# Expert-tile stage: residual and index columns staged through a GpSimd copy so row buffers recycle earlier, with a longer peeled prologue and start-up DMAs split over two queues

A Trainium2 kernel in raw Bass, reviewed for correctness before it was run.

## The reference

~~~python
import numpy as np
import jax
import jax.numpy as jnp
def _softmax(x, axis=-1):
    return jax.nn.softmax(x, axis=axis)
def _gelu(x):
    return jax.nn.gelu(x, approximate=True)
def _silu(x):
    return jax.nn.silu(x)
def _sigmoid(x):
    return jax.nn.sigmoid(x)
def _layernorm(x, axis=-1, eps=1e-05):
    m = jnp.mean(x, axis=axis, keepdims=True)
    v = jnp.var(x, axis=axis, keepdims=True)
    return (x - m) / jnp.sqrt(v + eps)
def _scatter_add(tgt, idx, src, axis=0):
    return tgt.at[idx].add(src)
def _segment_sum(src, seg, n):
    return jax.ops.segment_sum(src, seg, n)
kernel_name = 'mk_seq_postln_d1_jaxref_r8_d09752'
def setup_inputs(seed: int=0):
    np.random.seed(seed)
    _w = jnp.asarray
    def _L0_attn_setup():
        import jax, jax.numpy as jnp
        import numpy as np
        D_MODEL = 128
        N_HEADS = 16
        N_KV = 4
        HEAD_DIM = D_MODEL // N_HEADS
        SEQ = 256
        BATCH = 2
        CAP = 50.0
        EPS = 1e-05
        THETA = 10000.0
        def _rms_norm(x, eps=EPS):
            return x * jax.lax.rsqrt(jnp.mean(jnp.square(x), axis=-1, keepdims=True) + eps)
        def _rope_cos_sin(seq_len, head_dim, theta=THETA):
            inv_freq = 1.0 / theta ** (jnp.arange(0, head_dim, 2, dtype=jnp.float32) / head_dim)
            freqs = jnp.arange(seq_len, dtype=jnp.float32)[:, None] * inv_freq[None, :]
            return (jnp.cos(freqs)[None, :, None, :], jnp.sin(freqs)[None, :, None, :])
        def _apply_rope(x, cos, sin):
            d = x.shape[-1] // 2
            x1, x2 = (x[..., :d], x[..., d:])
            return jnp.concatenate([x1 * cos - x2 * sin, x2 * cos + x1 * sin], axis=-1).astype(x.dtype)
        key = jax.random.key(seed)
        ks = jax.random.split(key, 5)
        s = 0.02
        return {'x': jax.random.normal(ks[0], (BATCH, SEQ, D_MODEL), dtype=jnp.float32), 'w_q': jax.random.normal(ks[1], (D_MODEL, N_HEADS * HEAD_DIM), dtype=jnp.float32) * s, 'w_k': jax.random.normal(ks[2], (D_MODEL, N_KV * HEAD_DIM), dtype=jnp.float32) * s, 'w_v': jax.random.normal(ks[3], (D_MODEL, N_KV * HEAD_DIM), dtype=jnp.float32) * s, 'w_o': jax.random.normal(ks[4], (N_HEADS * HEAD_DIM, D_MODEL), dtype=jnp.float32) * s}
    _L0_attn_in = _L0_attn_setup()
    def _L0_ffn_setup():
        import jax, jax.numpy as jnp
        import numpy as np
        B, S, H, NH, E, F = (4, 128, 128, 16, 8, 512)
        D = H // NH
        EPS = 1e-05
        def _layernorm(x, g, b):
            mu = jnp.mean(x, axis=-1, keepdims=True)
            var = jnp.var(x, axis=-1, keepdims=True)
            return (x - mu) * jax.lax.rsqrt(var + EPS) * g + b
        key = jax.random.key(seed)
        ks = jax.random.split(key, 16)
        s = 0.02
        return {'x': jax.random.normal(ks[0], (B, S, H), jnp.float32), 'ln1_g': jnp.ones((H,), jnp.float32), 'ln1_b': jnp.zeros((H,), jnp.float32), 'ln2_g': jnp.ones((H,), jnp.float32), 'ln2_b': jnp.zeros((H,), jnp.float32), 'wq': jax.random.normal(ks[1], (H, H), jnp.float32) * s, 'bq': jnp.zeros((H,), jnp.float32), 'wk': jax.random.normal(ks[2], (H, H), jnp.float32) * s, 'bk': jnp.zeros((H,), jnp.float32), 'wv': jax.random.normal(ks[3], (H, H), jnp.float32) * s, 'bv': jnp.zeros((H,), jnp.float32), 'wo': jax.random.normal(ks[4], (H, H), jnp.float32) * s, 'bo': jnp.zeros((H,), jnp.float32), 'gate_w': jax.random.normal(ks[5], (H, E), jnp.float32) * s, 'gate_b': jnp.zeros((E,), jnp.float32), 'w1': jax.random.normal(ks[6], (E, H, F), jnp.float32) * s, 'b1': jnp.zeros((E, F), jnp.float32), 'w2': jax.random.normal(ks[7], (E, F, H), jnp.float32) * s, 'b2': jnp.zeros((E, H), jnp.float32)}
    _L0_ffn_in = _L0_ffn_setup()
    _d = {'L0_attn_x': _L0_attn_in['x'], 'L0_attn_w_q': _L0_attn_in['w_q'], 'L0_attn_w_k': _L0_attn_in['w_k'], 'L0_attn_w_v': _L0_attn_in['w_v'], 'L0_attn_w_o': _L0_attn_in['w_o'], 'L0_ffn_ln1_g': _L0_ffn_in['ln1_g'], 'L0_ffn_ln1_b': _L0_ffn_in['ln1_b'], 'L0_ffn_ln2_g': _L0_ffn_in['ln2_g'], 'L0_ffn_ln2_b': _L0_ffn_in['ln2_b'], 'L0_ffn_wq': _L0_ffn_in['wq'], 'L0_ffn_bq': _L0_ffn_in['bq'], 'L0_ffn_wk': _L0_ffn_in['wk'], 'L0_ffn_bk': _L0_ffn_in['bk'], 'L0_ffn_wv': _L0_ffn_in['wv'], 'L0_ffn_bv': _L0_ffn_in['bv'], 'L0_ffn_wo': _L0_ffn_in['wo'], 'L0_ffn_bo': _L0_ffn_in['bo'], 'L0_ffn_gate_w': _L0_ffn_in['gate_w'], 'L0_ffn_gate_b': _L0_ffn_in['gate_b'], 'L0_ffn_w1': _L0_ffn_in['w1'], 'L0_ffn_b1': _L0_ffn_in['b1'], 'L0_ffn_w2': _L0_ffn_in['w2'], 'L0_ffn_b2': _L0_ffn_in['b2']}
    _x0 = _d['L0_attn_x']
    _d['L0_attn_x'] = jax.random.normal(jax.random.fold_in(jax.random.key(seed), 1), (16, 256, 128), dtype=_x0.dtype)
    del _x0
    return _d
def reference(L0_attn_x, L0_attn_w_q, L0_attn_w_k, L0_attn_w_v, L0_attn_w_o, L0_ffn_ln1_g, L0_ffn_ln1_b, L0_ffn_ln2_g, L0_ffn_ln2_b, L0_ffn_wq, L0_ffn_bq, L0_ffn_wk, L0_ffn_bk, L0_ffn_wv, L0_ffn_bv, L0_ffn_wo, L0_ffn_bo, L0_ffn_gate_w, L0_ffn_gate_b, L0_ffn_w1, L0_ffn_b1, L0_ffn_w2, L0_ffn_b2):
    def _L0_attn_ref(x, w_q, w_k, w_v, w_o):
        import jax, jax.numpy as jnp
        import numpy as np
        D_MODEL = 128
        N_HEADS = 16
        N_KV = 4
        HEAD_DIM = D_MODEL // N_HEADS
        SEQ = 256
        BATCH = 2
        CAP = 50.0
        EPS = 1e-05
        THETA = 10000.0
        def _rms_norm(x, eps=EPS):
            return x * jax.lax.rsqrt(jnp.mean(jnp.square(x), axis=-1, keepdims=True) + eps)
        def _rope_cos_sin(seq_len, head_dim, theta=THETA):
            inv_freq = 1.0 / theta ** (jnp.arange(0, head_dim, 2, dtype=jnp.float32) / head_dim)
            freqs = jnp.arange(seq_len, dtype=jnp.float32)[:, None] * inv_freq[None, :]
            return (jnp.cos(freqs)[None, :, None, :], jnp.sin(freqs)[None, :, None, :])
        def _apply_rope(x, cos, sin):
            d = x.shape[-1] // 2
            x1, x2 = (x[..., :d], x[..., d:])
            return jnp.concatenate([x1 * cos - x2 * sin, x2 * cos + x1 * sin], axis=-1).astype(x.dtype)
        B, S, _ = x.shape
        q = (x @ w_q).reshape(B, S, N_HEADS, HEAD_DIM)
        k = (x @ w_k).reshape(B, S, N_KV, HEAD_DIM)
        v = (x @ w_v).reshape(B, S, N_KV, HEAD_DIM)
        q = _rms_norm(q)
        k = _rms_norm(k)
        cos, sin = _rope_cos_sin(S, HEAD_DIM)
        q = _apply_rope(q, cos, sin)
        k = _apply_rope(k, cos, sin)
        rep = N_HEADS // N_KV
        k = jnp.repeat(k, rep, axis=2)
        v = jnp.repeat(v, rep, axis=2)
        scores = jnp.einsum('bqhd,bkhd->bhqk', q, k) / np.sqrt(HEAD_DIM).astype(np.float32)
        scores = jnp.tanh(scores.astype(jnp.float32) / CAP) * CAP
        causal = jnp.tril(jnp.ones((S, S), dtype=bool))
        scores = jnp.where(causal[None, None], scores, -jnp.inf)
        probs = jax.nn.softmax(scores, axis=-1)
        y = jnp.einsum('bhqk,bkhd->bqhd', probs, v).reshape(B, S, N_HEADS * HEAD_DIM)
        return y @ w_o
    def _L0_ffn_ref(x, ln1_g, ln1_b, ln2_g, ln2_b, wq, bq, wk, bk, wv, bv, wo, bo, gate_w, gate_b, w1, b1, w2, b2):
        import jax, jax.numpy as jnp
        import numpy as np
        B, S, H, NH, E, F = (4, 128, 128, 16, 8, 512)
        D = H // NH
        EPS = 1e-05
        def _layernorm(x, g, b):
            mu = jnp.mean(x, axis=-1, keepdims=True)
            var = jnp.var(x, axis=-1, keepdims=True)
            return (x - mu) * jax.lax.rsqrt(var + EPS) * g + b
        b, s, h = x.shape
        hn = _layernorm(x, ln1_g, ln1_b)
        q = (hn @ wq + bq).reshape(b, s, NH, D).transpose(0, 2, 1, 3)
        k = (hn @ wk + bk).reshape(b, s, NH, D).transpose(0, 2, 1, 3)
        v = (hn @ wv + bv).reshape(b, s, NH, D).transpose(0, 2, 1, 3)
        scores = jnp.einsum('bhqd,bhkd->bhqk', q, k) / jnp.sqrt(jnp.float32(D))
        attn = jax.nn.softmax(scores, axis=-1)
        o = jnp.einsum('bhqk,bhkd->bhqd', attn, v)
        o = o.transpose(0, 2, 1, 3).reshape(b, s, h)
        x = x + (o @ wo + bo)
        hn2 = _layernorm(x, ln2_g, ln2_b).reshape(-1, h)
        logits = hn2 @ gate_w + gate_b
        idx = jnp.argmax(logits, axis=-1)
        mid = jax.nn.relu(jnp.einsum('th,ehf->etf', hn2, w1) + b1[:, None, :])
        y = jnp.einsum('etf,efh->eth', mid, w2) + b2[:, None, :]
        moe = y[idx, jnp.arange(hn2.shape[0])]
        return x + moe.reshape(b, s, h)
    x = L0_attn_x
    x = _layernorm(x + _L0_attn_ref(x, L0_attn_w_q, L0_attn_w_k, L0_attn_w_v, L0_attn_w_o), axis=-1)
    x = _layernorm(x + _L0_ffn_ref(x, L0_ffn_ln1_g, L0_ffn_ln1_b, L0_ffn_ln2_g, L0_ffn_ln2_b, L0_ffn_wq, L0_ffn_bq, L0_ffn_wk, L0_ffn_bk, L0_ffn_wv, L0_ffn_bv, L0_ffn_wo, L0_ffn_bo, L0_ffn_gate_w, L0_ffn_gate_b, L0_ffn_w1, L0_ffn_b1, L0_ffn_w2, L0_ffn_b2), axis=-1)
    return x
_drawn_inputs = setup_inputs
def setup_inputs(seed=0):
    import zlib
    import numpy as np
    out = dict(_drawn_inputs(seed))
    spreads = {'L0_ffn_ln1_g': (1.0, 0.6),
     'L0_ffn_ln1_b': (0.0, 0.8),
     'L0_ffn_ln2_g': (1.0, 0.2),
     'L0_ffn_ln2_b': (0.0, 0.391),
     'L0_ffn_bq': (0.0, 0.8),
     'L0_ffn_bk': (0.0, 0.8),
     'L0_ffn_bv': (0.0, 0.491),
     'L0_ffn_bo': (0.0, 0.1),
     'L0_ffn_gate_b': (0.0, 0.1),
     'L0_ffn_b1': (0.0, 0.533),
     'L0_ffn_b2': (0.0, 0.1)}
    factors = {'L0_attn_w_q': 6.578,
     'L0_attn_w_k': 6.326,
     'L0_attn_w_v': 4.774,
     'L0_attn_w_o': 4.71,
     'L0_ffn_wq': 8.0,
     'L0_ffn_wk': 8.0,
     'L0_ffn_wv': 7.735,
     'L0_ffn_wo': 3.617}
    for name, (base, spread) in spreads.items():
        noise = np.random.default_rng([zlib.crc32(name.encode()), seed]).standard_normal(out[name].shape)
        drawn = base * np.exp(spread * noise) if base else spread * noise
        out[name] = jnp.asarray(drawn.astype(out[name].dtype))
    for name, factor in factors.items():
        out[name] = (out[name] * factor).astype(out[name].dtype)
    return out
~~~

## The kernel before

This version passed the check below.

Parts that the change does not touch are left out, as marked.

~~~python
from contextlib import ExitStack
import numpy as np
import concourse.bass as bass
from concourse import mybir
ALU = mybir.AluOpType
ACT = mybir.ActivationFunctionType
F32 = mybir.dt.float32
F16 = mybir.dt.float16
I32 = mybir.dt.int32
X = mybir.AxisListType.X
P = 128
B, S, D = 16, 256, 128
NH, NKV, HD = 16, 4, 8
G = NH // 4
T = S // P
E, FF = 8, 512
FC = FF // P
CAP = 50.0
EPS = 1e-5
ISQ = 1.0 / np.sqrt(np.float32(HD))
MS = 64.0
HQ = T * NH
HK = T * NKV
HA = HQ + HK
TOK = B * S
REGION = TOK + P
SLOTS = -(-(TOK // P + E - 1) // 4) * 4
IDLE = SLOTS - TOK // P
ROWS = E * REGION + IDLE * P
ROW = 264
NCONST = dict(revexp=2 * E, base=E, ids=4, part=1, steps=E * (TOK // P), upto=E * E, slot=SLOTS * E,
              slotrow=SLOTS, half=HA)
def constants():
# ... lines 34 to 44 left out
    small = dict(
        revexp=rows(np.tile(E - e, 2)),
# ... lines 47 to 49 left out
        steps=rows(np.tile(np.arange(TOK // P) * P, (E, 1))),
# ... lines 51 to 74 left out
class Steps:
    def __init__(self, sem, names):
        self.sem, self.names = sem, names.split()
    def upto(self, n, name):
        return n.times(len(self.names), self.names.index(name) + 1)
def wait_value(eng, sem, v, apart):
    if not isinstance(v, int) or v > 0:
        if apart is not None and not isinstance(v, int):
            v = eng.to_reg(v)
            eng.wait_ge(apart, 1)
        eng.wait_ge(sem, v)
def wait(eng, steps, n, name, apart=None):
    wait_value(eng, steps.sem, steps.upto(n, name), apart)
def wait_turn(eng, sem, n, buffers, each, apart=None):
    wait_value(eng, sem, n.i * (n.scale // buffers * each) + (n.off // buffers + 1) * each, apart)
def post_ln_block(nc, x, w_q, w_k, w_v, w_o, ln1_g, ln1_b, ln2_g, ln2_b, wq, bq, wk, bk, wv, bv, wo, bo,
                  gate_w, gate_b, w1, b1, w2, b2, c_rope, c_square, c_small, out):
    with ExitStack() as ctx:
        def sb(name, shape, dt=F32):
            return ctx.enter_context(nc.sbuf_tensor(name, shape, dt))
        def psum(name, shape, dt=F32):
            return ctx.enter_context(nc.psum_tensor(name, shape, dt))
        def sem(name):
            return ctx.enter_context(nc.semaphore(name))
        def steps(name, names):
            return Steps(sem(name), names)
        routed = nc.dram_tensor("routed_rows", (ROWS, ROW), F32).ap()
# ... lines 102 to 188 left out
        csum = sb("csum", [P, E])
        jump = sb("jump", [P, E])
        slote = sb("slote", [P, SLOTS])
        slotr = sb("slotr", [P, SLOTS])
        slots = sb("slots", [P, 2, SLOTS], I32)
        padf = sb("padf", [P, E])
        padpos = sb("padpos", [P, E], I32)
        padrow = sb("padrow", [P, ROW])
        room = p1[:].rearrange("p u s -> p (u s)")
        taken = [0]
        def tile(n, width):
            o = taken[0]
            taken[0] += n * width
            return room[:, o:o + n * width].rearrange("p (n w) -> p n w", n=n)
        t_row, t_y = tile(4, ROW), tile(4, D)
        t_hT, t_z = tile(2, P), tile(2, D)
        t_mid, t_midT = tile(2, FF), tile(2, FF)
        full, below = tile(E, TOK // P), tile(E, E)
        passed, pjump = tile(SLOTS, E), tile(SLOTS, E)
        t_st = sb("t_st", [P, 2, 6])
        t_mv = sb("t_mv", [P, 2, 2])
        t_ve = sb("t_ve", [P, 2, 1])
        t_rs = sb("t_rs", [P, 2, 1])
        t_idx = sb("t_idx", [P, 4], I32)
        ps_hT = [scores1[:, 512 * j:512 * j + P] for j in range(2)]
        ps_up = [scores2[:, 512 * j:512 * j + FF] for j in range(2)]
        ps_mT = [prep1[:], prep2[:]]
        ps_down = [out1[:, 0:D], out2[:, 0:D]]
        o = 0
        const = {}
        for k, n in NCONST.items():
# ... lines 220 to 222 left out
        prep1h, prep2h = prep1[:].bitcast(F16), prep2[:].bitcast(F16)
        consts_in, weights_in, experts_in = sem("consts_in"), sem("weights_in"), sem("experts_in")
        v_setup, p_setup, idle_rows = sem("v_setup"), sem("p_setup"), sem("idle_rows")
        x_in = [sem("x_in0"), sem("x_in1")]
        xr_in = [sem("xr_in0"), sem("xr_in1")]
# ... lines 228 to 241 left out
        MAXES = " ".join(f"max{j}" for j in range(4 * G))
# ... lines 243 to 248 left out
        e_t = steps("e_t", " ".join(f"sc{j}" for j in range(8)))
        e_s = steps("e_s", " ".join(f"exp{j}" for j in range(8)))
        f_t = steps("f_t", "pv0 pv1 ob0 ob1 oT y hT gate rank")
        f_s = steps("f_s", "pv0 pv1 oT hT")
        f_v = steps("f_v", "rec0 o0 rec1 o1 x2 st mv sum ve xh id lg top eq rev top2 hot rb0 rb1 place posf pos")
        f_p = steps("f_p", "x1b rstd")
        r_v = steps("r_v", "padf pad cnt full ntile below csum jump passed e pjump r row e7 es")
        pads_out = sem("pads_out")
        tile_in = [sem(f"tile_in{j}") for j in range(4)]
        hT_t, up_t, mT_t, down_t = (steps(f"{k}_t", "x") for k in ("hT", "up", "mT", "down"))
        hT_s, relu_s = steps("hT_s", "x"), steps("relu_s", "x")
        up_v = steps("up_v", "x")
        z_v = steps("z_v", "z zb st mv ve idx")
        y_v = steps("y_v", "y")
        rstd_p = steps("rstd_p", "x")
        y_out = [sem(f"y_out{j}") for j in range(4)]
        x_d = x.rearrange("b s d -> (b s) d")
        out_d = out.rearrange("b s d -> (b s) d")
        LOADS = [(ident[:], c_square), (rope[:].rearrange("p a b -> p (a b)"), c_rope), (small[:], c_small)]
        WEIGHTS = [
            *[(w_qkv1[:, 32 * g:32 * g + 32].rearrange("p (i e) -> p i e", i=4),
               w_q.rearrange("d (i g e) -> d g i e", i=4, g=G)[:, g]) for g in range(G)],
            (w_qkv1[:, D:D + 32], w_k), (w_qkv1[:, D + 32:D + 64], w_v),
            (w_qkv2[:, 0:D], wq), (w_qkv2[:, D:2 * D], wk), (w_qkv2[:, 2 * D:3 * D], wv), (w_out2[:], wo),
            (w_gate[:], gate_w),
        ] + [(w_out1[32 * g + 8 * i:32 * g + 8 * i + 8, :], w_o[(4 * i + g) * 8:(4 * i + g) * 8 + 8, :])
             for g in range(G) for i in range(4)] + [
            (ln_cols[:, j:j + 1], v.rearrange("(d a) -> d a", a=1)) for j, v in enumerate((ln1_g, ln1_b, ln2_g, ln2_b))
        ] + [
            (dst, v.rearrange("(a d) -> a d", a=1).broadcast_to([P, v.shape[0]]))
            for dst, v in ((b_qkv2[:, 0:D], bq), (b_qkv2[:, D:2 * D], bk), (b_qkv2[:, 2 * D:3 * D], bv),
                           (b_out2[:], bo), (b_gate[:, 0, :], gate_b), (b_gate[:, 1, :], gate_b))
        ]
        EXPERTS = [
# ... lines 283 to 287 left out
        V_SETUP, P_SETUP = 8, 4
        BATCH_AHEAD = dict(a_load=5, a_xT=4, a_qkv=4, a_split=4, a_qT=4, a_kT=4, c_load=3, b_unit=3, c_pv0=3,
# ... lines 290 to 292 left out
        MOST_AHEAD, LEAST_AHEAD = max(BATCH_AHEAD.values()), min(BATCH_AHEAD.values())
        ORDER = """a_load c_load b_unit0 f_pv1 c_pv1 d_xT a_xT
# ... lines 295 to 307 left out
        SEQ = [(k, BATCH_AHEAD[k] if k in BATCH_AHEAD else BATCH_AHEAD[k.rstrip("0123456789")]) for k in ORDER]
        def pipeline(eng, parts):
            def iteration(n):
                for name, ahead in SEQ:
# ... lines 312 to 316 left out
            for k in range(-MOST_AHEAD, 2):
                iteration(At(2, 0, k))
            pairs = (B - MOST_AHEAD) // 2
            with eng.Fori(1, pairs) as i:
                for c in range(2):
                    iteration(At(2, i, c))
            for k in range(2 * pairs, B - LEAST_AHEAD):
                iteration(At(2, 0, k))
        TILE_SEQ = [("hT", 1), ("up", 0), ("mT", -1), ("down", -2), ("y", -3)]
        def experts(eng, parts):
            def slot(n):
                for name, ahead in TILE_SEQ:
                    at = n + ahead
                    if name in parts and (not at.plain or 0 <= at.off < SLOTS):
                        parts[name](at, at.off % 4)
            for k in range(-1, 4):
                slot(At(4, 0, k))
            with eng.Fori(1, SLOTS // 4 - 1) as i:
                for c in range(4):
                    slot(At(4, i, c))
            for k in range(SLOTS - 4, SLOTS + 3):
                slot(At(4, 0, k))
        UNITS1 = [(0, (0,)), (0, (1,)), (1, (0, 1)), (0, (2,)), (0, (3,)), (1, (2, 3))]
        block = ctx.enter_context(nc.Block())
        @block.sync
        def _(sp):
            for dst, src in LOADS:
                sp.dma_start(dst, src).then_inc(consts_in, 16)
            def a_load(n, par):
                wait(sp, a_t, n - 2, "xT", apart=v_setup)
                sp.dma_start(xs[:, par], x_d[bass.ds(n.times(S), S), :].rearrange("(t p) d -> p t d", p=P)
                             ).then_inc(x_in[par], 16)
            def c_load(n, par):
                wait(sp, c_v, n - 2, "res", apart=v_setup)
                sp.dma_start(xr[:, par], x_d[bass.ds(n.times(S), S), :].rearrange("(t p) d -> p t d", p=P)
                             ).then_inc(xr_in[par], 16)
            def d_kT(n, par):
                wait(sp, d_s, n, "kc", apart=v_setup)
                wait(sp, e_t, n - 2, "sc7", apart=v_setup)
                for i in range(4):
                    sp.dma_start(km2[32 * i:32 * i + 32, par, :, i, :], kc2[32 * i:32 * i + 32, :, :]
                                 ).then_inc(km_in[par], 16)
            def d_m(n, par):
                wait(sp, d_s, n, "mT", apart=v_setup)
                for i in range(4):
                    sp.dma_start(qs2[32 * i + 24:32 * i + 25, par, :, :], mT2[4 * i:4 * i + 4, :]
                                 ).then_inc(m_in[par], 16)
            for dst, src in WEIGHTS:
                sp.dma_start(dst, src).then_inc(weights_in, 16)
            for dst, src in EXPERTS:
                sp.dma_start(dst, src).then_inc(experts_in, 16)
            sp.wait_ge(v_setup, V_SETUP)
            sp.wait_ge(p_setup, P_SETUP)
            for j in range(IDLE):
                sp.dma_start(routed[E * REGION + j * P:E * REGION + (j + 1) * P, :], padrow[:, :]
                             ).then_inc(idle_rows, 16)
            pipeline(sp, dict(a_load=a_load, c_load=c_load, d_kT=d_kT, d_m=d_m))
            for j in range(2):
                sp.wait_ge(rows_out[j], 16 * T * B // 2)
            sp.wait_ge(pads_out, 16 * E)
            sp.wait_ge(idle_rows, 16 * IDLE)
            plan = At(1, 0, 0)
            wait(sp, r_v, plan, "es", apart=v_setup)
            def load_tile(s, q):
                wait(sp, z_v, s - 4, "idx", apart=v_setup)
                at = sp.value_load(slots[0:1, 1, bass.ds(s.times(1), 1)], min_val=0, max_val=ROWS - P)
                sp.dma_start(t_row[:, q, :], routed[bass.ds(at, P), :]).then_inc(tile_in[q], 16)
            for q in range(4):
                load_tile(At(4, 0, q), q)
            with sp.Fori(1, SLOTS // 4) as i:
                for q in range(4):
                    load_tile(At(4, i, q), q)
            for q in range(4):
                sp.wait_ge(y_out[q], 16 * (SLOTS // 4))
        @block.tensor
        def _(pe):
            pe.wait_ge(consts_in, 16 * len(LOADS))
            pe.wait_ge(weights_in, 16 * len(WEIGHTS))
            pe.wait_ge(v_setup, V_SETUP)
            pe.wait_ge(p_setup, P_SETUP)
            def a_xT(n, par):
                wait_turn(pe, x_in[par], n, 2, 16)
# ... lines 399 to 498 left out
            def d_qT(n, par):
                wait(pe, d_p, n, "stack")
                turn_stack(0)
            def d_kT(n, par):
                wait(pe, d_s, n, "qs")
                turn_stack(HQ)
            def d_max(n, par, j):
# ... lines 506 to 514 left out
                nc.tensor.matmul((prep2, prep1)[j % 2][:], qs2[:, par, g, t * P:(t + 1) * P],
                                 km2[:, par, g, 2 * k:2 * k + 2, :].rearrange("p i s -> p (i s)"),
                                 start=True, stop=True).then_inc(d_t.sem, 1)
            def d_m(n, par):
                wait(pe, d_v, n, "nm")
                for t in range(T):
# ... lines 521 to 564 left out
            def f_gate(n, par):
                wait(pe, f_s, n, "hT")
                for t in range(T):
                    mm = nc.tensor.matmul(out2[:, t * E:(t + 1) * E], h2T[:, t * P:(t + 1) * P], w_gate[:],
# ... lines 569 to 576 left out
            pipeline(pe, dict(a_xT=a_xT, a_qkv=a_qkv, a_qT=a_qT, a_kT=a_kT, b_unit=b_unit, c_pv=c_pv, c_ob=c_ob,
                              c_oT=c_oT, c_y=c_y, d_xT=d_xT, d_qkv=d_qkv, d_qT=d_qT, d_kT=d_kT, d_max=d_max,
                              d_m=d_m, e_unit=e_unit, f_pv=f_pv, f_ob=f_ob, f_oT=f_oT, f_y=f_y, f_hT=f_hT,
                              f_gate=f_gate, f_rank=f_rank))
            pe.wait_ge(experts_in, 16 * len(EXPERTS))
            wait(pe, r_v, At(1, 0, 0), "es")
            def expert(s):
                return pe.value_load(slots[0:1, 0, bass.ds(s.times(1), 1)], min_val=0, max_val=E - 1)
            def hT(s, q):
                wait_turn(pe, tile_in[q], s, 4, 16)
                wait(pe, hT_s, s - 2, "x")
                nc.tensor.transpose(ps_hT[q % 2], t_row[:, q, 0:D], eye).then_inc(hT_t.sem, 1)
            def up(s, q):
                e = expert(s)
# ... lines 591 to 594 left out
            def mT(s, q):
                wait(pe, up_v, s, "x")
                wait(pe, relu_s, s - 2, "x")
                for c in range(FC):
                    mm = nc.tensor.transpose(ps_mT[q % 2][:, c * P:(c + 1) * P],
                                             t_mid[:, q % 2, c * P:(c + 1) * P], eye)
                mm.then_inc(mT_t.sem, 1)
            def down(s, q):
                e = expert(s)
                wait(pe, relu_s, s, "x")
                wait(pe, z_v, s - 2, "z")
                for c in range(FC):
                    mm = nc.tensor.matmul(ps_down[q % 2], t_midT[:, q % 2, c * P:(c + 1) * P],
                                          w_down[:, bass.ds(e * FF + c * P, D)], start=(c == 0), stop=(c == FC - 1))
                mm.then_inc(down_t.sem, 1)
            experts(pe, dict(hT=hT, up=up, mT=mT, down=down))
        @block.scalar
        def _(act):
            act.wait_ge(weights_in, 16 * len(WEIGHTS))
            def a_xT(n, par):
                wait(act, a_t, n, "xT")
                nc.scalar.copy(xT[:], prep1[:, 0:S]).then_inc(a_s.sem, 1)
            def a_qT(n, par):
                wait(act, a_t, n, "qT")
                wait(act, b_t, n - 2, "sc5")
                nc.scalar.copy(qs1[:, par].rearrange("p g s -> p (g s)"), prep1h).then_inc(a_s.sem, 1)
            def b_unit(n, par, u):
                wait(act, b_t, n, f"sc{u}")
                wait(act, c_t, n - 1, f"pv{u // 3}")
                nc.scalar.activation(p1[:, u], scores1[:], ACT.Tanh, scale=float(ISQ / CAP)).then_inc(b_s.sem, 1)
                wait(act, b_s, n, f"tanh{u}")
                nc.scalar.activation(p1[:, u], p1[:, u], ACT.Exp, scale=CAP).then_inc(b_s.sem, 1)
            def c_pv(n, par, j):
                wait(act, c_t, n, f"pv{j}")
                wait(act, c_t, n - 1, "ob1")
                nc.scalar.copy(sums1[:, 2 * j:2 * j + 2, :].rearrange("p g s -> p (g s)"), out1[:]
                               ).then_inc(c_s.sem, 1)
            def c_oT(n, par):
                wait(act, c_t, n, "oT")
                nc.scalar.copy(oT1[:], out1[:, 0:S]).then_inc(c_s.sem, 1)
            def d_xT(n, par):
                wait(act, d_t, n, "xT")
                nc.scalar.activation(hnT[:], prep2[:, 0:S], ACT.Identity, scale=ln_cols[:, 0:1],
                                     bias=ln_cols[:, 1:2]).then_inc(d_s.sem, 1)
            def d_qT(n, par):
                wait(act, d_t, n, "qT")
                wait(act, e_t, n - 2, "sc7")
                nc.scalar.copy(qs2[:, par].rearrange("p g s -> p (g s)"), prep2h).then_inc(d_s.sem, 1)
            def d_kT(n, par):
                wait(act, d_t, n, "kT")
                wait_turn(act, km_in[1 - par], n - 1, 2, 64)
                nc.scalar.copy(kc2[:].rearrange("p g s -> p (g s)"), prep2h).then_inc(d_s.sem, 1)
            def d_m(n, par):
                wait(act, d_t, n, "mT")
                wait_turn(act, m_in[1 - par], n - 1, 2, 64)
                nc.scalar.copy(mT2[:], prep2[0:NH, 0:S]).then_inc(d_s.sem, 1)
            def e_unit(n, par, u):
                wait(act, e_t, n, f"sc{u}")
                wait(act, f_t, n - 1, f"pv{u // 4}")
                nc.scalar.activation(p2[:, u], scores2[:], ACT.Exp, scale=float(ISQ)).then_inc(e_s.sem, 1)
            def f_pv(n, par, j):
                wait(act, f_t, n, f"pv{j}")
                wait(act, f_t, n - 1, "ob1")
                nc.scalar.copy(sums2[:, 2 * j:2 * j + 2, :].rearrange("p g s -> p (g s)"), out2[:]
                               ).then_inc(f_s.sem, 1)
            def f_oT(n, par):
                wait(act, f_t, n, "oT")
                nc.scalar.copy(oT2[:], out2[:, 0:S]).then_inc(f_s.sem, 1)
            def f_hT(n, par):
                wait(act, f_t, n, "hT")
                nc.scalar.activation(h2T[:], out2[:, 0:S], ACT.Identity, scale=ln_cols[:, 2:3],
                                     bias=ln_cols[:, 3:4]).then_inc(f_s.sem, 1)
            pipeline(act, dict(a_xT=a_xT, a_qT=a_qT, b_unit=b_unit, c_pv=c_pv, c_oT=c_oT, d_xT=d_xT, d_qT=d_qT,
                               d_kT=d_kT, d_m=d_m, e_unit=e_unit, f_pv=f_pv, f_oT=f_oT, f_hT=f_hT))
            def hT(s, q):
                wait(act, hT_t, s, "x")
                wait(act, up_t, s - 2, "x")
                nc.scalar.activation(t_hT[:, q % 2, :], ps_hT[q % 2], ACT.Identity, scale=ln_cols[:, 2:3],
                                     bias=ln_cols[:, 3:4]).then_inc(hT_s.sem, 1)
            def mT(s, q):
                wait(act, mT_t, s, "x")
                wait(act, down_t, s - 2, "x")
                nc.scalar.activation(t_midT[:, q % 2, :], ps_mT[q % 2], ACT.Relu).then_inc(relu_s.sem, 1)
            experts(act, dict(hT=hT, mT=mT))
        @block.vector
        def _(dve):
# ... lines 681 to 690 left out
            nc.vector.memset(v2[:], 1.0).then_inc(v_setup, 1)
            dve.wait_ge(p_setup, P_SETUP)
            dve.wait_ge(v_setup, V_SETUP)
            dve.wait_ge(weights_in, 16 * len(WEIGHTS))
            cosines, sines = rope[:, 0, :], rope[:, 1, :].rearrange("p (h a e) -> p h a e", a=2, e=HD // 2)
            def a_qkv(n, par):
# ... lines 697 to 709 left out
                wait(dve, a_v, n, "sum")
                nc.vector.tensor_scalar(ms1[:], ss1[:], 1.0 / HD, EPS, ALU.mult, ALU.add).then_inc(a_v.sem, 1)
                nc.vector.tensor_tensor(rot1[:], qk1[:], cosines, ALU.mult).then_inc(a_v.sem, 1)
                q4 = qk1[:].rearrange("p (h a e) -> p h a e", a=2, e=HD // 2)
# ... lines 714 to 717 left out
                wait(dve, a_v, n, "sin")
                nc.vector.tensor_tensor(rot1[:], rot1[:], sq1[:], ALU.add).then_inc(a_v.sem, 1)
            def a_split(n, par):
                wait(dve, a_v, n, "rot")
# ... lines 722 to 758 left out
            def c_y(n, par):
                wait(dve, c_t, n, "y")
                wait_turn(dve, xr_in[par], n, 2, 16)
                nc.vector.tensor_tensor(r1[:], out1[:, 0:T * D].rearrange("p (t d) -> p t d", t=T), xr[:, par],
                                        ALU.add).then_inc(c_v.sem, 1)
                wait(dve, c_v, n, "res")
                moments(r1, st1, mv1, n, c_v)
                wait(dve, c_v, n, "mv")
                nc.vector.tensor_scalar(ve1[:], mv1[:, :, 1], EPS, None, ALU.add).then_inc(c_v.sem, 1)
            def norm(dst, src, mv, rl):
                for t in range(T):
                    last = nc.vector.tensor_scalar(dst(t), src[:, t, :], mv[:, t, 0:1], rl[:, t:t + 1],
# ... lines 771 to 777 left out
            def d_ln(n, par):
                wait(dve, c_v, n, "x1")
                moments(x1[:, par], st2, mv2, n, g_v)
                wait(dve, g_v, n, "mv")
                nc.vector.tensor_scalar(ve2[:], mv2[:, :, 1], EPS, None, ALU.add).then_inc(g_v.sem, 1)
            def d_xh(n, par):
                wait(dve, d_p, n, "rstd")
                wait(dve, d_t, n - 1, "xT")
                norm(lambda t: xh2[:, t, :], x1[:, par], mv2, rl2).then_inc(g_v.sem, 1)
            def d_qkv(n, par, t):
# ... lines 788 to 793 left out
                nc.vector.tensor_tensor(
                    v2[:, par, t, :, 0:HD], prep2[:, 2 * D:3 * D].rearrange("p (h e) -> p h e", h=NH),
                    b_qkv2[:, 2 * D:3 * D].rearrange("p (h e) -> p h e", h=NH), ALU.add).then_inc(d_v.sem, 1)
            def d_split(n, par):
                wait(dve, d_v, n, "qkv1")
# ... lines 799 to 806 left out
            def d_max(n, par, j):
                wait(dve, d_t, n, f"max{j}")
                g, t, k = j // 4, j // 2 % 2, j % 2
                nc.vector.tensor_reduce(mx2[:, t, 2 * k:2 * k + 2, g], (prep2, prep1)[j % 2][:].rearrange("p (i s) -> p i s", i=2),
                                        X, ALU.max).then_inc(d_v.sem, 1)
            def d_m(n, par):
                wait(dve, d_v, n, "max15")
                wait(dve, d_t, n - 1, "mT")
# ... lines 815 to 820 left out
            def f_y(n, par):
                wait(dve, f_t, n, "y")
                wait(dve, f_p, n, "x1b")
                nc.vector.tensor_tensor(r2[:], out2[:, 0:T * D].rearrange("p (t d) -> p t d", t=T), x1b[:],
                                        ALU.add).then_inc(f_v.sem, 1)
                wait(dve, f_v, n, "x2")
                moments(r2, st3, mv3, n, f_v)
                nc.vector.tensor_tensor(row[:, par, :, D:2 * D], row[:, par, :, D:2 * D], r2[:], ALU.add).then_inc(f_v.sem, 1)
                wait(dve, f_v, n, "mv")
                nc.vector.tensor_scalar(ve3[:], mv3[:, :, 1], EPS, None, ALU.add).then_inc(f_v.sem, 1)
            def f_ln(n, par):
                wait(dve, f_p, n, "rstd")
# ... lines 833 to 835 left out
            def f_gate(n, par):
# ... lines 837 to 839 left out
                nc.vector.tensor_tensor(lg[:], out2[:, 0:T * E].rearrange("p (t e) -> p t e", t=T), b_gate[:],
                                        ALU.add).then_inc(f_v.sem, 1)
                wait(dve, f_v, n, "lg")
                nc.vector.tensor_reduce(top[:], lg[:], X, ALU.max).then_inc(f_v.sem, 1)
# ... lines 844 to 852 left out
            def f_rank(n, par):
                wait(dve, f_t, n, "rank")
                for t in range(T):
                    if t:
                        wait(dve, f_v, n, "rb0")
                    nc.vector.tensor_tensor(
                        rb[:, t], out2[:, 0:2 * T * E].rearrange("p (k t e) -> p k t e", k=2, t=T)[:, :, t, :],
                        rb[:, 1 - t, 1, :].rearrange("p (a e) -> p a e", a=1).broadcast_to([P, 2, E]),
                        ALU.add).then_inc(f_v.sem, 1)
                wait(dve, f_v, n, "rb1")
                nc.vector.tensor_tensor(place[:], rb[:, :, 0, :], hot[:], ALU.mult).then_inc(f_v.sem, 1)
                wait(dve, f_v, n, "place")
                nc.vector.tensor_reduce(posf[:], place[:], X, ALU.add).then_inc(f_v.sem, 1)
                wait(dve, f_v, n, "posf")
                nc.vector.tensor_copy(pos[:, par, :], posf[:]).then_inc(f_v.sem, 1)
# ... lines 868 to 886 left out
            done(nc.vector.tensor_tensor(below[:], const["upto"].rearrange("p (e k) -> p e k", e=E),
                                         under(ntile[:], E), ALU.mult), "below")
            done(nc.vector.tensor_reduce(csum[:], below[:], X, ALU.add), "csum")
            done(nc.vector.tensor_scalar(jump[:], ntile[:], float(-P), float(REGION), ALU.mult, ALU.add), "jump")
            done(nc.vector.tensor_tensor(passed[:], const["slot"].rearrange("p (s e) -> p s e", e=E),
                                         under(csum[:], SLOTS), ALU.is_ge), "passed")
            done(nc.vector.tensor_reduce(slote[:], passed[:], X, ALU.add), "e")
            done(nc.vector.tensor_tensor(pjump[:], passed[:], under(jump[:], SLOTS), ALU.mult), "pjump")
            done(nc.vector.tensor_reduce(slotr[:], pjump[:], X, ALU.add), "r")
            done(nc.vector.tensor_tensor(slots[:, 1, :], slotr[:], const["slotrow"], ALU.add), "row")
            done(nc.vector.tensor_scalar(slote[:], slote[:], float(E - 1), None, ALU.min), "e7")
            done(nc.vector.tensor_copy(slots[:, 0, :], slote[:]), "es")
            dve.wait_ge(experts_in, 16 * len(EXPERTS))
            def expert(s):
                return dve.value_load(slots[0:1, 0, bass.ds(s.times(1), 1)], min_val=0, max_val=E - 1)
            def up(s, q):
                e = expert(s)
                wait(dve, up_t, s, "x")
                wait(dve, mT_t, s - 2, "x")
                nc.vector.tensor_tensor(t_mid[:, q % 2, :], ps_up[q % 2], b_up[:, bass.ds(e * FF, FF)], ALU.add
                                        ).then_inc(up_v.sem, 1)
            def down(s, q):
                h = q % 2
                e = expert(s)
                wait(dve, down_t, s, "x")
                wait(dve, y_v, s - 2, "y")
                nc.vector.tensor_tensor(t_z[:, h, :], ps_down[h], t_row[:, q, D:2 * D], ALU.add).then_inc(z_v.sem, 1)
                wait(dve, z_v, s, "z")
                nc.vector.tensor_tensor(t_z[:, h, :], t_z[:, h, :], b_down[:, bass.ds(e * D, D)], ALU.add
                                        ).then_inc(z_v.sem, 1)
                wait(dve, z_v, s, "zb")
                nc.vector.bn_stats(t_st[:, h, :], t_z[:, h, :]).then_inc(z_v.sem, 1)
                wait(dve, z_v, s, "st", apart=v_setup)
                nc.vector.bn_aggr(t_mv[:, h, :], t_st[:, h, :]).then_inc(z_v.sem, 1)
                wait(dve, z_v, s, "mv")
                nc.vector.tensor_scalar(t_ve[:, h, :], t_mv[:, h, 1:2], EPS, None, ALU.add).then_inc(z_v.sem, 1)
                wait_turn(dve, y_out[q], s - 4, 4, 16)
                nc.vector.tensor_copy(t_idx[:, q:q + 1], t_row[:, q, 2 * D:2 * D + 1]).then_inc(z_v.sem, 1)
            def y(s, q):
                h = q % 2
                wait(dve, rstd_p, s, "x")
                nc.vector.tensor_scalar(t_y[:, q, :], t_z[:, h, :], t_mv[:, h, 0:1], t_rs[:, h, :],
                                        ALU.subtract, ALU.mult).then_inc(y_v.sem, 1)
            experts(dve, dict(up=up, down=down, y=y))
        @block.gpsimd
        def _(pool):
            nc.gpsimd.memset(km1[:].rearrange("p a i s -> p (a i s)").bitcast(F32), 0.0).then_inc(p_setup, 1)
            nc.gpsimd.memset(v1[:], 1.0).then_inc(p_setup, 1)
            nc.gpsimd.memset(stack2[:, :, 3 * HD:], 0.0).then_inc(p_setup, 1)
            pool.wait_ge(p_setup, 3)
            nc.gpsimd.memset(stack2[:, HQ:, 3 * HD:3 * HD + 1], MS).then_inc(p_setup, 1)
            pool.wait_ge(consts_in, 16 * len(LOADS))
            pool.wait_ge(weights_in, 16 * len(WEIGHTS))
            pool.wait_ge(v_setup, V_SETUP)
            pool.wait_ge(p_setup, P_SETUP)
            half = const["half"]
            def a_qkv(n, par):
                wait(pool, a_v, n, "ms", apart=v_setup)
                nc.gpsimd.tensor_tensor(rs1[:], ms1[:], half, ALU.pow).then_inc(a_p.sem, 1)
            def move(dst, src):
                return nc.gpsimd.tensor_scalar(dst, src, 1.0, None, ALU.mult)
            def a_split(n, par):
                wait(pool, a_v, n, "lo", apart=v_setup)
                hi, lo = stack1[:, :, 0:HD], stack1[:, :, 3 * HD:]
                move(stack1[:, 0:HQ, HD:2 * HD], hi[:, 0:HQ])
                move(stack1[:, 0:HQ, 2 * HD:3 * HD], lo[:, 0:HQ])
                move(stack1[:, HQ:, HD:2 * HD], lo[:, HQ:])
                move(stack1[:, HQ:, 2 * HD:3 * HD], hi[:, HQ:]).then_inc(a_p.sem, 1)
            def b_unit(n, par, u):
                wait(pool, b_s, n, f"exp{u}", apart=v_setup)
                if UNITS1[u][0] == 0:
                    w = p1[:, u].rearrange("p (i s) -> p i s", i=4)[:, :, 0:P]
# ... lines 959 to 962 left out
            def c_y(n, par):
                wait(pool, c_v, n, "ve", apart=v_setup)
                nc.gpsimd.tensor_tensor(rl1[:], ve1[:], half[:, 0:T], ALU.pow).then_inc(c_p.sem, 1)
            def d_ln(n, par):
                wait(pool, g_v, n, "ve", apart=v_setup)
                nc.gpsimd.tensor_tensor(rl2[:], ve2[:], half[:, 0:T], ALU.pow).then_inc(d_p.sem, 1)
            def d_split(n, par):
                wait(pool, d_v, n, "lo", apart=v_setup)
                move(stack2[:, 0:HQ, HD:2 * HD], stack2[:, 0:HQ, 0:HD])
                move(stack2[:, HQ:, 2 * HD:3 * HD], stack2[:, HQ:, 0:HD]).then_inc(d_p.sem, 1)
            def d_keep(n, par):
                wait(pool, c_v, n, "x1", apart=v_setup)
                wait_turn(pool, rows_out[par], n - 2, 2, 16 * T, apart=v_setup)
                move(row[:, par, :, D:2 * D], x1[:, par]).then_inc(k_p.sem, 1)
            def f_pv(n, par, j):
                if j == 0:
                    wait(pool, f_v, n - 1, "x2", apart=v_setup)
                    wait(pool, k_p, n, "keep", apart=v_setup)
                    nc.gpsimd.tensor_tensor(x1b[:], row[:, par, :, D:2 * D],
                                            b_out2[:].rearrange("p (a d) -> p a d", a=1).broadcast_to([P, T, D]),
                                            ALU.add).then_inc(f_p.sem, 1)
            def f_y(n, par):
                wait(pool, f_v, n, "ve", apart=v_setup)
                nc.gpsimd.tensor_tensor(rl3[:], ve3[:], half[:, 0:T], ALU.pow).then_inc(f_p.sem, 1)
            def f_scatter(n, par):
                wait(pool, f_v, n, "pos", apart=v_setup)
                for t in range(T):
                    pool.indirect_dma_start(
                        out=routed, out_offset=bass.IndirectOffsetOnAxis(ap=pos[:, par, t:t + 1], axis=0),
                        in_=row[:, par, t, :], in_offset=None).then_inc(rows_out[par], 16)
            pipeline(pool, dict(a_qkv=a_qkv, a_split=a_split, b_unit=b_unit, c_y=c_y, d_ln=d_ln, d_split=d_split,
                                d_keep=d_keep, f_pv=f_pv, f_y=f_y, f_scatter=f_scatter))
            wait(pool, r_v, At(1, 0, 0), "pad", apart=v_setup)
            for e in range(E):
                pool.indirect_dma_start(
                    out=routed, out_offset=bass.IndirectOffsetOnAxis(ap=padpos[:, e:e + 1], axis=0),
                    in_=padrow[:, :], in_offset=None).then_inc(pads_out, 16)
            def down(s, q):
                wait(pool, z_v, s, "ve", apart=v_setup)
                nc.gpsimd.tensor_tensor(t_rs[:, q % 2, :], t_ve[:, q % 2, :], half[:, 0:1], ALU.pow
                                        ).then_inc(rstd_p.sem, 1)
            def y(s, q):
                wait(pool, y_v, s, "y", apart=v_setup)
                pool.indirect_dma_start(
                    out=out_d, out_offset=bass.IndirectOffsetOnAxis(ap=t_idx[:, q:q + 1], axis=0),
                    in_=t_y[:, q, :], in_offset=None, bounds_check=TOK - 1, oob_is_err=False
                ).then_inc(y_out[q], 16)
            experts(pool, dict(down=down, y=y))
_INS = ["L0_attn_x", "L0_attn_w_q", "L0_attn_w_k", "L0_attn_w_v", "L0_attn_w_o", "L0_ffn_ln1_g", "L0_ffn_ln1_b",
        "L0_ffn_ln2_g", "L0_ffn_ln2_b", "L0_ffn_wq", "L0_ffn_bq", "L0_ffn_wk", "L0_ffn_bk", "L0_ffn_wv",
        "L0_ffn_bv", "L0_ffn_wo", "L0_ffn_bo", "L0_ffn_gate_w", "L0_ffn_gate_b", "L0_ffn_w1", "L0_ffn_b1",
        "L0_ffn_w2", "L0_ffn_b2"]
def kernel(**inputs):
    import concourse.bacc as bacc
    from concourse.bass_utils import run_bass_kernel_spmd
    nc = bacc.Bacc("TRN2", target_bir_lowering=False, num_devices=1)
    arrays, args = {}, []
    for name, a in [(k, inputs[k]) for k in _INS] + list(constants().items()):
        a = np.ascontiguousarray(a)
        arrays[f"in_{name}"] = a
        args.append(nc.dram_tensor(f"in_{name}", a.shape, mybir.dt.from_np(a.dtype), kind="ExternalInput").ap())
    out = nc.dram_tensor("out_0", (B, S, D), F32, kind="ExternalOutput").ap()
    post_ln_block(nc, *args, out)
# ... lines 1026 to 1028 left out
~~~

## The change

The expert phase held each loaded row tile until the Vector engine had taken its residual and token index, so the next load into that buffer waited for almost the whole chain. GpSimd now copies the residual and index columns into a four-deep `t_res` as soon as a tile lands. `load_tile` then waits only for the transpose and that copy, so loads run further ahead. At start-up the weight DMAs are divided between the SP and Activation queues, the expert weights go to Activation, and the idle-row fills move behind the batch pipeline.

~~~diff
--- before.py
+++ after.py
@@ -200,8 +200,9 @@
             o = taken[0]
             taken[0] += n * width
             return room[:, o:o + n * width].rearrange("p (n w) -> p n w", n=n)
         t_row, t_y = tile(4, ROW), tile(4, D)
+        t_res = tile(4, ROW - D)
         t_hT, t_z = tile(2, P), tile(2, D)
         t_mid, t_midT = tile(2, FF), tile(2, FF)
         full, below = tile(E, TOK // P), tile(E, E)
         passed, pjump = tile(SLOTS, E), tile(SLOTS, E)
@@ -260,8 +261,9 @@
         up_v = steps("up_v", "x")
         z_v = steps("z_v", "z zb st mv ve idx")
         y_v = steps("y_v", "y")
         rstd_p = steps("rstd_p", "x")
+        res_p = steps("res_p", "x")
         y_out = [sem(f"y_out{j}") for j in range(4)]
         x_d = x.rearrange("b s d -> (b s) d")
         out_d = out.rearrange("b s d -> (b s) d")
         LOADS = [(ident[:], c_square), (rope[:].rearrange("p a b -> p (a b)"), c_rope), (small[:], c_small)]
@@ -328,11 +330,11 @@
                 for name, ahead in TILE_SEQ:
                     at = n + ahead
                     if name in parts and (not at.plain or 0 <= at.off < SLOTS):
                         parts[name](at, at.off % 4)
-            for k in range(-1, 4):
+            for k in range(-1, 8):
                 slot(At(4, 0, k))
-            with eng.Fori(1, SLOTS // 4 - 1) as i:
+            with eng.Fori(2, SLOTS // 4 - 1) as i:
                 for c in range(4):
                     slot(At(4, i, c))
             for k in range(SLOTS - 4, SLOTS + 3):
                 slot(At(4, 0, k))
@@ -360,26 +362,25 @@
                 wait(sp, d_s, n, "mT", apart=v_setup)
                 for i in range(4):
                     sp.dma_start(qs2[32 * i + 24:32 * i + 25, par, :, :], mT2[4 * i:4 * i + 4, :]
                                  ).then_inc(m_in[par], 16)
-            for dst, src in WEIGHTS:
+            for dst, src in WEIGHTS[::2]:
                 sp.dma_start(dst, src).then_inc(weights_in, 16)
-            for dst, src in EXPERTS:
-                sp.dma_start(dst, src).then_inc(experts_in, 16)
+            sp.wait_ge(p_setup, P_SETUP)
             sp.wait_ge(v_setup, V_SETUP)
-            sp.wait_ge(p_setup, P_SETUP)
+            pipeline(sp, dict(a_load=a_load, c_load=c_load, d_kT=d_kT, d_m=d_m))
             for j in range(IDLE):
                 sp.dma_start(routed[E * REGION + j * P:E * REGION + (j + 1) * P, :], padrow[:, :]
                              ).then_inc(idle_rows, 16)
-            pipeline(sp, dict(a_load=a_load, c_load=c_load, d_kT=d_kT, d_m=d_m))
             for j in range(2):
                 sp.wait_ge(rows_out[j], 16 * T * B // 2)
             sp.wait_ge(pads_out, 16 * E)
             sp.wait_ge(idle_rows, 16 * IDLE)
             plan = At(1, 0, 0)
             wait(sp, r_v, plan, "es", apart=v_setup)
             def load_tile(s, q):
-                wait(sp, z_v, s - 4, "idx", apart=v_setup)
+                wait(sp, hT_t, s - 4, "x", apart=v_setup)
+                wait(sp, res_p, s - 4, "x", apart=v_setup)
                 at = sp.value_load(slots[0:1, 1, bass.ds(s.times(1), 1)], min_val=0, max_val=ROWS - P)
                 sp.dma_start(t_row[:, q, :], routed[bass.ds(at, P), :]).then_inc(tile_in[q], 16)
             for q in range(4):
                 load_tile(At(4, 0, q), q)
@@ -609,8 +610,12 @@
                 mm.then_inc(down_t.sem, 1)
             experts(pe, dict(hT=hT, up=up, mT=mT, down=down))
         @block.scalar
         def _(act):
+            for dst, src in WEIGHTS[1::2]:
+                act.dma_start(dst, src).then_inc(weights_in, 16)
+            for dst, src in EXPERTS:
+                act.dma_start(dst, src).then_inc(experts_in, 16)
             act.wait_ge(weights_in, 16 * len(WEIGHTS))
             def a_xT(n, par):
                 wait(act, a_t, n, "xT")
                 nc.scalar.copy(xT[:], prep1[:, 0:S]).then_inc(a_s.sem, 1)
@@ -908,10 +913,11 @@
             def down(s, q):
                 h = q % 2
                 e = expert(s)
                 wait(dve, down_t, s, "x")
+                wait(dve, res_p, s, "x")
                 wait(dve, y_v, s - 2, "y")
-                nc.vector.tensor_tensor(t_z[:, h, :], ps_down[h], t_row[:, q, D:2 * D], ALU.add).then_inc(z_v.sem, 1)
+                nc.vector.tensor_tensor(t_z[:, h, :], ps_down[h], t_res[:, q, 0:D], ALU.add).then_inc(z_v.sem, 1)
                 wait(dve, z_v, s, "z")
                 nc.vector.tensor_tensor(t_z[:, h, :], t_z[:, h, :], b_down[:, bass.ds(e * D, D)], ALU.add
                                         ).then_inc(z_v.sem, 1)
                 wait(dve, z_v, s, "zb")
@@ -920,9 +926,9 @@
                 nc.vector.bn_aggr(t_mv[:, h, :], t_st[:, h, :]).then_inc(z_v.sem, 1)
                 wait(dve, z_v, s, "mv")
                 nc.vector.tensor_scalar(t_ve[:, h, :], t_mv[:, h, 1:2], EPS, None, ALU.add).then_inc(z_v.sem, 1)
                 wait_turn(dve, y_out[q], s - 4, 4, 16)
-                nc.vector.tensor_copy(t_idx[:, q:q + 1], t_row[:, q, 2 * D:2 * D + 1]).then_inc(z_v.sem, 1)
+                nc.vector.tensor_copy(t_idx[:, q:q + 1], t_res[:, q, D:D + 1]).then_inc(z_v.sem, 1)
             def y(s, q):
                 h = q % 2
                 wait(dve, rstd_p, s, "x")
                 nc.vector.tensor_scalar(t_y[:, q, :], t_z[:, h, :], t_mv[:, h, 0:1], t_rs[:, h, :],
@@ -996,8 +1002,12 @@
             for e in range(E):
                 pool.indirect_dma_start(
                     out=routed, out_offset=bass.IndirectOffsetOnAxis(ap=padpos[:, e:e + 1], axis=0),
                     in_=padrow[:, :], in_offset=None).then_inc(pads_out, 16)
+            def hT(s, q):
+                wait_turn(pool, tile_in[q], s, 4, 16, apart=v_setup)
+                wait(pool, z_v, s - 4, "idx", apart=v_setup)
+                move(t_res[:, q, :], t_row[:, q, D:]).then_inc(res_p.sem, 1)
             def down(s, q):
                 wait(pool, z_v, s, "ve", apart=v_setup)
                 nc.gpsimd.tensor_tensor(t_rs[:, q % 2, :], t_ve[:, q % 2, :], half[:, 0:1], ALU.pow
                                         ).then_inc(rstd_p.sem, 1)
@@ -1006,9 +1016,9 @@
                 pool.indirect_dma_start(
                     out=out_d, out_offset=bass.IndirectOffsetOnAxis(ap=t_idx[:, q:q + 1], axis=0),
                     in_=t_y[:, q, :], in_offset=None, bounds_check=TOK - 1, oob_is_err=False
                 ).then_inc(y_out[q], 16)
-            experts(pool, dict(down=down, y=y))
+            experts(pool, dict(hT=hT, down=down, y=y))
 _INS = ["L0_attn_x", "L0_attn_w_q", "L0_attn_w_k", "L0_attn_w_v", "L0_attn_w_o", "L0_ffn_ln1_g", "L0_ffn_ln1_b",
         "L0_ffn_ln2_g", "L0_ffn_ln2_b", "L0_ffn_wq", "L0_ffn_bq", "L0_ffn_wk", "L0_ffn_bk", "L0_ffn_wv",
         "L0_ffn_bv", "L0_ffn_wo", "L0_ffn_bo", "L0_ffn_gate_w", "L0_ffn_gate_b", "L0_ffn_w1", "L0_ffn_b1",
         "L0_ffn_w2", "L0_ffn_b2"]
~~~

## The check

The check is the build for the chip, then a run in the instruction-level simulator with its race detector on. The run must end, and the outputs must be finite and agree with the reference within bounds. The ways it can end:

A. it passes
B. a data race: two accesses to the same memory (SBUF, PSUM or DRAM) that nothing orders, a PSUM bank conflict among them
C. a semaphore race: a wait that different increments can meet, or an increment or clear that is not ordered with a wait and can change what the wait sees
D. deadlock or hang: instructions wait on each other for ever, whether the build finds the cycle, the simulator stops, or the run times out
E. NaN or inf turns up in an output or on the way
F. wrong values: finite, but they differ from the reference by more than the check allows
G. a read of memory that was never written or still holds another tile's data, or an access out of bounds
H. the build refuses the kernel: no space, an operand or instruction that the hardware rules do not allow, or a check of the builder such as low-precision accumulation
I. the chip stops the program with an error

## The review, before the run

**`t_row` reuse.** SP writes `t_row[:, q]`. PE reads columns 0:128 (`hT`) and GpSimd reads 128:264 (`move(t_res[:, q, :], t_row[:, q, D:])`). The Vector engine no longer touches it, since both of its old reads now name `t_res`. `load_tile` waits for `hT_t` and `res_p` at s-4, which covers both readers. For s = 0..3 the values are -3..0 and are skipped; in the loop they are s-3. Safe.

**`t_res`.** GpSimd writes it after `tile_in` and after `z_v` "idx" of s-4, which is count 6(s-4)+6. The Vector reads are the `z` add and the `t_idx` copy. Both follow `wait(dve, res_p, s, "x")`, and "idx" is the last read. Old column 2D = 256 becomes 256-128 = 128 = `D`, as written. Safe.

**`tile_in[q]`.** It now has two waiters, PE and GpSimd. The load for s+4 is issued only after `hT_t(s)` and `res_p(s)`, so both waits have passed before a further increment can arrive. At s = 36 (i = 8, off = 4) the value is 8·16 + 2·16 = 160, the tenth load of q = 0. Correct.

**Peeled loop.** Slots -1..7 are plain, `Fori(2, 9)` covers 8..35, and the tail covers 36..42. Every part sees each of the 40 slots once. At n = 8, `down` has s = 6, and its `y_out` wait is 2·16 + (-6//4+1)·16 = 16, the single earlier store on q = 2. SP loads 4 + 9·4 = 40 tiles.

**Deadlock.** In slot n GpSimd runs `hT(n+1)`, `down(n-2)`, `y(n-3)`.
- `hT(n+1)` needs "idx" of n-3, from Vector slot n-1.
- That needs `res_p(n-3)` from GpSimd slot n-4 and `y_out` of n-7, issued in GpSimd slot n-4.
- It also needs `y_v(n-5)`, hence `rstd_p(n-5)` from GpSimd slot n-3.
- The load of n+1 needs only `hT_t(n-3)` and `res_p(n-3)`.

Every dependency points to an earlier slot for `hT(n+1)`, so there is no cycle through it.

**Space.** With `t_res` the carved total is 1056+512+544+256+256+1024+1024+256+64+320+320 = 5632 floats. Six units of 1024 in `p1` give 6144. The shifted tiles overlay `p1` only after the batch pipeline: loads follow `rows_out` and `r_v` "es", and these follow PE's last reads of `p1`.

**Start-up.** `WEIGHTS[::2]` and `WEIGHTS[1::2]` cover the list. Every visible wait on `weights_in` is for the full `16 * len(WEIGHTS)`, so two incrementing queues leave no partial count to misread. `EXPERTS` are issued before Activation's first wait, and PE and Vector both wait for `experts_in`. Plain copies from the Activation queue are allowed: the Trainium skill's DMA page counts it as hardware descriptor generation, like SP. PE still waits for `consts_in`, so work behind its semaphores is ordered after the constants.

**Idle rows.** They start at `E * REGION`, beyond all expert regions, and `idle_rows` is awaited before the first load. Their bytes are disjoint from the scatters. No wait on `idle_rows` orders the two in either version. A detector that widened indirect writes to all of `routed`, yet trusted queue order, could object now.

**Numerics.** The copy multiplies fp32 by 1.0, so indices up to 4096 stay exact.

**Least trusted place.** The copy takes all 136 columns, and 257..263 of each row were never read by a compute instruction before. The question is whether the setup of `row` left them unwritten. The scatter already sent `row[:, par, t, :]` in full and passed. The fills of `row` and `padrow` are not shown, and only that indirect evidence closes the point.

Chances: A 81%, B 4%, C 2%, D 3%, E 5%, F 1%, G 2%, H 2%, I 0%.

Forecast: A.

## The result

The version passed the check.

## Which parts matter

Each of these was run through the same check:

- the change without its part at lines 364 to 373 (from `for dst, src in WEIGHTS:`) of the kernel before: failed with a data race ("RaceCondition: Single-core race (core 0) / WRITE(w_qkv1) without proper synchronization with prior op WRITE(w_qkv1) that updates weights_in to 16, but this WRITE only waited on weights_in >= 0. Both are SDMA packets (numbered per (queue, engine) ring, over the whole run, in the order their producers registered them): prior is packets on HWDGE queue of Activation (qActDynamicHW) engines 0,1,2,3,4,5,6,7,8,9,10,11,12,13,14,15 (#0 on engine 0); current is packets on HWDGE queue of SP (qSPDynamicHW) engines 0,1,2,3,4,5,6,7,8,9,10,11,12,13,14,15 (#4 on engine ")
- the change without its part at lines 381 to 613 (from `wait(sp, z_v, s - 4, "idx", apart=v_setup)`) of the kernel before: deadlocked ("DeadlockException: Deadlock detected! / simulate(): machine quiescent with 5 timeline(s) still parked — deadlock: /   core 0 I-4582: parked on SemWait { wait: SyncWait { sync_type: semaphore, id: 101, ant_name: Some("weights_in"), wait_mode: sem_ge_imm, wait_value: Some(592), wait_reg: None }, receive_overhead_ns: 4 }")
- the change without its part at lines 912 to 924 (from `wait(dve, y_v, s - 2, "y")`) of the kernel before: failed with a data race ("RaceCondition: Single-core race (core 0) / READ(p1) without proper synchronization with prior op WRITE(p1) that updates tile_in0 to 32, but this READ only waited on tile_in0 >= 16. The prior op is SDMA packets on HWDGE queue of SP (qSPDynamicHW) engines 0,1,2,3,4,5,6,7,8,9,10,11,12,13,14,15 (#194 on engine 0). / Prior Instruction I-388 :  SP DMACopy out=[dt.float32@p1_set:[[6144, 128], [1, 264]], R64[SP_bcreg0_lo:SP_bcreg0_hi]] in=[dt.float32@routed_rows_set:R[SP_tmp_386][[264, 128], [1, 264]], R64[SP_bcreg0_lo:SP_bcreg0_hi]] queue=qSPDynamicHW mode=Copy")

## Why

**Row buffers, `t_row`.** In the version that passed, PE reads columns 0:128 and GpSimd reads the other 136. Both finish before the buffer is loaded again, because `load_tile` waits `wait(sp, hT_t, s - 4, "x", apart=v_setup)` and `wait(sp, res_p, s - 4, "x", apart=v_setup)`. Those two waits suffice only because the Vector engine no longer reads `t_row`.

The run without the part at 912 to 924 shows this. There `down` kept its old `t_row` reads, and the detector reported a READ of `p1` that "only waited on tile_in0 >= 16" against a WRITE that brings `tile_in0` to 32. For q = 0 the first load is tile 0 (16) and the second is tile 4 (32). In code order `hT(s)` runs in slot s-1 on PE and GpSimd, while Vector's `down(s)` runs in slot s+2. The next load could therefore start well before the old read. The printed text does not name the reading instruction. By the code, Vector's reads are the only ones the two waits do not cover.

**Staged copy, `t_res`.** Vector reads it after `wait(dve, res_p, s, "x")`. GpSimd overwrites it after `wait(pool, z_v, s - 4, "idx", apart=v_setup)`. GpSimd's own `down(s)` in slot s+2 already waits for "ve", which follows the `z` add, and `hT(s+4)` comes in slot s+3. The "idx" wait names the `t_idx` copy itself. From s = 1 on, GpSimd's `y(s-1)`, also in slot s+2, waits for a Vector instruction issued behind that copy. For s = 0 there is no such `y`, so naming an earlier step there could leave that copy reading a later tile's token index (not run).

**Start-up DMAs.** `WEIGHTS` has 4 + 2 + 5 + 16 + 4 + 6 = 37 entries, so a full wait is 592, the value in the deadlock message. SP issues 19 of them and Activation 18.

- Without the part at 364 to 373, SP issued all 37 while Activation still issued its 18. The detector reported two unordered writes of `w_qkv1`, one from each queue. The 55 completions could also have let the 592 wait pass early. That run also issued `EXPERTS` from SP as well as Activation and put the idle rows back ahead of the pipeline.
- Without the part at 381 to 613, Activation issued none. SP's 19 give 304. In code order SP's DMAs come first, then the waits for 592 on PE, Activation, Vector and GpSimd. No other instruction shown could supply the other 288, and SP parks behind the engines it feeds. This is a missing producer, not a cycle of mutual waits.

The second of these runs also restored the old wait in `load_tile`. It stopped at start-up, so it says nothing about that wait.

**Semaphore counts.** SP loads 4 + 9·4 = 40 tiles, and the peeled slots, `Fori(2, 9)` and the tail run each part for each of the 40 slots once. `tile_in[q]` has two waiters now, but the next increment on it needs both `hT_t(s)` and `res_p(s)`, so both waits have passed before it can arrive.

**Space.** The carved tiles total 5632 floats. The race message prints a partition step of 6144 for `p1`, so `t_res` fits.

**Idle rows.** They lie from `E * REGION` upward and SP waits for `idle_rows` before the first load. Moving them behind the pipeline raised no report.

**Not settled.** The peeled prologue, the `t_res` allocation and GpSimd's `hT` were not left out one at a time (not run). Whether `Fori(1, …)` would still have passed is unknown. The pass shows no NaN was caught from columns 257 to 263, but the fill of `row` and `padrow` is in lines left out.

## On a chip

The pass says nothing of speed. The new GpSimd copy reads SBUF, and by the Trainium skill's page on SBUF such an instruction contends with a Vector instruction that has two SBUF inputs, such as the `t_z` plus `b_down` add, so some of the time gained by earlier loads may be lost. Nothing shown measures it.

## The review in hindsight

The forecast was right. The deciding step was the first one: listing every remaining reader of `t_row` and matching each to one of the two waits in `load_tile`. The run with Vector's old reads put back failed with a race against a row-buffer load, and by the code those reads are the ones that list would have left uncovered.

The start-up paragraph also held. It checked that the two slices cover the list and that the visible waits ask for the full total. The two runs that broke this pairing failed by a double write and by missing increments.

There is one real gap. The deadlock paragraph claims "Every dependency points to an earlier slot" but follows only the GpSimd, Vector and SP legs; of PE it names just `hT_t(n-3)`. Vector's `down(n-3)` also needs `down_t(n-3)`, which PE issues in its slot n-1 behind `hT(n)`. That in turn needs load n, hence `res_p(n-4)` from GpSimd slot n-5. The conclusion stands, but this leg should have been written out.

The least-trusted place, the columns after the token index, raised no error.

## What to carry to other kernels

When a buffer's release is moved to an earlier event, list every engine that still reads the buffer and match each to a wait; leaving Vector's old reads in place gave a race here. When a list of DMAs is split between two issuing engines, check that the slices cover each entry exactly once and that the increments add up to the awaited total. An entry issued twice gave unordered writes, and entries issued by nobody gave a deadlock.
